# A change to a kernel

A Trainium2 kernel in Tile. Each change is traced through the code before it is run; then its result is given, and at the end why.

## The inputs

The reference program's inputs, by name, type and shape:

~~~text
x: float32 [128, 128, 128, 1]
L0_tok_w1: float32 [8, 8, 1, 64]
L0_tok_g1: float32 [64]
L0_tok_b1: float32 [64]
L0_tok_m1: float32 [64]
L0_tok_v1: float32 [64]
L0_tok_w2: float32 [4, 4, 64, 256]
L0_tok_g2: float32 [256]
L0_tok_b2: float32 [256]
L0_tok_m2: float32 [256]
L0_tok_v2: float32 [256]
L0_attn_Wq: float32 [256, 256]
L0_attn_Wk: float32 [256, 256]
L0_attn_Wv: float32 [256, 256]
L0_attn_w_mlp: float32 [32]
L0_attn_b_mlp: float32 [1]
L0_ffn_norm_w: float32 [256]
L0_ffn_router_w: float32 [4, 256]
L0_ffn_router_b: float32 [4]
L0_ffn_qkv_w: float32 [4, 192, 64]
L0_ffn_proj_w: float32 [4, 64, 64]
L0_ffn_proj_b: float32 [4, 64]
L0_ffn_out_w: float32 [256, 256]
L1_attn_Wq: float32 [256, 256]
L1_attn_bq: float32 [256]
L1_attn_Wk: float32 [256, 256]
L1_attn_bk: float32 [256]
L1_attn_Wv: float32 [256, 256]
L1_attn_bv: float32 [256]
L1_ffn_gate_w: float32 [256, 8]
L1_ffn_gate_b: float32 [8]
L1_ffn_w1: float32 [8, 256, 1024]
L1_ffn_b1: float32 [8, 1024]
L1_ffn_w2: float32 [8, 1024, 256]
L1_ffn_b2: float32 [8, 256]
~~~

## The kernel

This version passes the check below. Parts that the changes do not touch are left out, as marked.

~~~python
from contextlib import ExitStack
import numpy as np
# ... lines 3 to 8 stand in the diff
I32 = mybir.dt.int32
AF = mybir.ActivationFunctionType
ALU = mybir.AluOpType
AX = mybir.AxisListType
PSUM = bass.MemoryType.PSUM
DRAM = bass.MemoryType.DRAM
P = 128
B = 128
T = 64
D = 256
LN_EPS = 1e-5
BN_EPS = 1e-3
E, CAP, F = 8, 1280, 1024
BLK = 256
NBLK = (B * T + E * (BLK - 1)) // BLK
NTILE = NBLK * BLK // P
class Ctx:
    def __init__(self, tc, const):
        nc = tc.nc
# ... lines 28 to 34 stand in the diff
        self.nhalf = const.tile([P, T], F32, name="nhalf")
        nc.vector.memset(self.nhalf, -0.5)
        self.zero = const.tile([P, 8], F32, name="zero")
        nc.vector.memset(self.zero, 0.0)
def bcast(ap, axis, n):
    v = ap.unsqueeze(axis)
    shape = list(v.shape)
    shape[axis] = n
    return v.to_broadcast(shape)
def tokenizer(c, x, w1, bn1, w2, bn2):
    tc, nc, h2 = c.tc, c.nc, c.h2
    with (
        tc.tile_pool(name="tw", bufs=1) as wp,
        tc.tile_pool(name="tx", bufs=3) as xp,
        tc.tile_pool(name="ta", bufs=6) as ap_,
        tc.tile_pool(name="tp1", bufs=3, space=PSUM) as ps1,
        tc.tile_pool(name="tp2", bufs=4, space=PSUM) as ps2,
# ... lines 52 to 77 left out
            xt = xp.tile([P, 8, B], F32, tag="xt", name="xt")
# ... lines 79 to 122 left out
def relu_attention(c, wqkv, wmlp, bmlp):
    tc, nc, h2 = c.tc, c.nc, c.h2
    NB = 16
    NP = NB // 2
    with (
        tc.tile_pool(name="aw", bufs=1) as wp,
        tc.tile_pool(name="an", bufs=2) as np_,
        tc.tile_pool(name="ab", bufs=2) as bp,
        tc.tile_pool(name="aat", bufs=1) as atp,
        tc.tile_pool(name="amv", bufs=3) as mvp,
        tc.tile_pool(name="amg", bufs=5) as mgp,
        tc.tile_pool(name="ae", bufs=3) as ep,
        tc.tile_pool(name="aps", bufs=2, space=PSUM) as pss,
        tc.tile_pool(name="apc", bufs=2, space=PSUM) as psc,
        tc.tile_pool(name="apq", bufs=3, space=PSUM) as psq,
        tc.tile_pool(name="apt", bufs=1, space=PSUM) as pst,
# ... lines 139 to 159 left out
            def __init__(self, b0):
                self.b0, self.p0 = b0, b0 // 2
                self.pc, self.q, self.ps = {}, {}, {}
            def statistics(self, half):
                if half == 0:
                    self.st = np_.tile([P, NP, 6], F32, tag="st", name="st")
                    self.mv = np_.tile([P, NP, 2], F32, tag="mv", name="mv")
# ... lines 167 to 170 left out
                self.rs = rs = np_.tile([P, NP], F32, tag="rs", name="rs")
                self.nb = nb = np_.tile([P, NP], F32, tag="nb", name="nb")
# ... lines 173 to 177 left out
            def normal(self, n):
                if n == 0:
                    self.xn = np_.tile([P, NP, D], F32, tag="xn", name="xn", bufs=1)
                i = slice(n, n + 1)
                nc.scalar.activation(
                    self.xn[:, n], h2[:, self.p0 + n], AF.Identity, bias=self.nb[:, i], scale=self.rs[:, i]
                )
            def transpose(self, i):
                if i == 0:
                    self.xT = bp.tile([P, 2, NP, P], F32, tag="xT", name="xT")
                self.ps["x", i] = pt = psq.tile([P, 2, 2, P], F32, tag="pq", name="pt")
                for fc in range(2):
                    for n in range(2):
                        nc.tensor.transpose(
                            pt[:, fc, n], self.xn[:, 2 * i + n, fc * P : fc * P + P], c.ident
                        )
# ... lines 194 to 283 left out
            def __init__(self, blk, q0):
                self.blk, self.q0, self.parts, self.m = blk, q0, {}, {}
                self.pc = blk.pc.pop(q0)
                self.pq = self.pc[:, : 2 * NB * 8].rearrange("p (c i t) -> p c i t", c=2, i=NB)
                self.q = blk.q.pop(q0)
            def begin(self):
                self.sc = pss.tile([P, 8, T], F32, tag="sc", name="sc")
                nc.tensor.matmul(self.sc, c.ident, bcast(self.blk.kb, 1, 8), start=True, stop=False)
# ... lines 292 to 324 left out
            def transpose(self):
                self.pt = pt = pst.tile([P, 8, 64], F32, tag="pt", name="pt")
                rows = c.ident.rearrange("p (a b r) -> p b a r", b=2, r=32)
                for j in range(8):
                    for par in range(2):
                        nc.tensor.matmul(
                            pt[par * 64 : par * 64 + 64, j], self.e[:, j], rows[:, par], start=True, stop=True
                        )
# ... lines 333 to 335 left out
                    blk.at = atp.tile([P, 64, T], F32, tag="at", name="at")
                nc.scalar.copy(blk.at[:, :, q0 : q0 + 8], self.pt.rearrange("p q c -> p c q"))
        blocks = [Block(b0) for b0 in range(0, B, NB)]
        work = {}
        def at(n, place, *steps):
            work.setdefault((max(n, 0), place if n >= 0 else "first"), []).extend(steps)
# ... lines 342 to 462 left out
def expert_attention(c, hd, normw, wr, br, wqkv, wvT, wproj, bproj, wout):
# ... lines 464 to 468 left out
        tc.tile_pool(name="fw", bufs=1) as wp,
        tc.tile_pool(name="fb", bufs=3) as bp,
        tc.tile_pool(name="fn", bufs=2) as np_,
        tc.tile_pool(name="fv", bufs=3) as vp,
        tc.tile_pool(name="fe", bufs=4) as ep,
        tc.tile_pool(name="fps", bufs=2, space=PSUM) as pss,
        tc.tile_pool(name="fpq", bufs=4, space=PSUM) as psq,
    ):
# ... lines 477 to 487 left out
        wv = wp.tile([32, 8, 64], F32, name="wv")
# ... lines 489 to 495 left out
        one = wp.tile([P, NB], F32, name="one")
# ... lines 497 to 511 left out
        pb = psq.tile([4, D], F32, tag="pq", name="pb")
        for fc in range(2):
# ... lines 514 to 524 left out
            def __init__(self, p0):
                self.p0, self.gT = p0, gTs[p0 // NB % 3]
            def statistics(self, n0):
                if n0 == 0:
                    self.mv = np_.tile([P, NB, 2], F32, tag="mv", name="mv")
                    self.st = np_.tile([P, NB, 6], F32, tag="st", name="st")
# ... lines 531 to 534 left out
                self.rs = rs = np_.tile([P, NB], F32, tag="rs", name="rs")
                self.ra = ra = np_.tile([P, NB], F32, tag="ra", name="ra")
                self.mr = mr = np_.tile([P, NB], F32, tag="mr", name="mr")
# ... lines 538 to 548 left out
            def normal(self, n):
                if n == 0:
                    self.xn = np_.tile([P, NB, D], F32, tag="xn", name="xn")
                hn, i, g = h2[:, self.p0 + n, :], slice(n, n + 1), nc.gpsimd
                g.tensor_scalar(
                    self.xn[:, n, :], hn, self.mv[:, n, 0:1], self.ra[:, i], ALU.subtract, ALU.mult
                )
                g.tensor_scalar(hn, hn, self.rs[:, i], self.mr[:, i], ALU.mult, ALU.subtract)
            def transpose(self, fc):
                self.pt = psq.tile([P, NB, P], F32, tag="pq", name="ptx")
                for n in range(NB):
                    nc.tensor.transpose(self.pt[:, n], self.xn[:, n, fc * P : fc * P + P], c.ident)
# ... lines 561 to 590 left out
            def __init__(self, p, blk):
                self.p, self.n, self.blk = p, p % NB, blk
                self.xT = blk.xT[:, :, p % NB, :]
                self.e, self.sm, self.pT = {}, {}, {}
                self.qk = vp.tile([P, 4, 2, 2, P], F32, tag="qk", name="qk", bufs=2)
                self.v = vp.tile([P, 4, 2, D], F32, tag="v", name="v")
# ... lines 597 to 694 left out
        blocks = [Block(p0) for p0 in range(0, NP, NB)]
        work = {}
        def at(n, place, f, *a):
            key = (n, place) if n >= 0 else "first"
            work.setdefault(key, []).append(lambda: f(*a))
# ... lines 700 to 721 left out
        with tc.manual_schedule():
# ... lines 723 to 726 left out
            for p in range(NP):
# ... lines 728 to 758 left out
                old, cur = cur, new
            for x in range(2):
                old.transposed(x)
            old.mixed()
# ... lines 763 to 769 stand in the diff
        tc.tile_pool(name="lw", bufs=1) as wp,
        tc.tile_pool(name="lg", bufs=2) as gp,
        tc.tile_pool(name="lh", bufs=1) as hp,
# ... lines 773 to 782 stand in the diff
        nc.scalar.dma_start(bs, bqk.partition_broadcast(P))
        bvs = wp.tile([P, 32], F32, name="bvs")
        nc.scalar.dma_start(bvs, bv)
        wgs = wp.tile([P, 4, 32], F32, name="wgs")
        nc.gpsimd.memset(wgs, 0.0)
# ... lines 788 to 790 left out
        ones = wp.tile([P, P], F32, name="ones")
# ... lines 792 to 794 left out
        for hh in range(2):
            nc.gpsimd.memset(share[hh * 64 : hh * 64 + 64, hh * 64 : hh * 64 + 64], 1.0 / 64)
        class Group:
            def __init__(self, g):
# ... lines 799 to 811 stand in the diff
            def factors(self):
                mean, var = self.mv[:, :, 0], self.mv[:, :, 1]
                nc.gpsimd.tensor_scalar_add(self.rs, var, LN_EPS)
                nc.gpsimd.tensor_tensor(self.rs, self.rs, c.nhalf[:, 0:NG], ALU.pow)
# ... lines 816 to 832 stand in the diff
                self.n, self.groups = n, groups
# ... lines 834 to 839 stand in the diff
                return self.groups[i // NG].xT[:, fc, i % NG, :]
            def queries_keys(self, i):
                self.pq = pq = psp.tile([P, 2 * D], F32, tag="pp", name="pq")
# ... lines 843 to 852 left out
                pv = psp.tile([P, 2, D], F32, tag="pp", name="pv")
# ... lines 854 to 862 left out
            def values_transposed(self, k):
                if k == 0:
                    self.vT = hp.tile([P, 32, B], F32, tag="vT", name="vT")
                pt = pst.tile([P, 4, B], F32, tag="pt", name="pt")
# ... lines 867 to 880 left out
            def maximum(self):
                pm = pss.tile([P, P], F32, tag="ps", name="pm")
                nc.tensor.transpose(pm, self.m[:, 0, :], c.ident)
                self.mc = hp.tile([P, 1], F32, tag="mc", name="mc")
                self.dg = hp.tile([P, P], F32, tag="dg", name="dg")
# ... lines 886 to 898 stand in the diff
            def k_max(self, hh):
# ... lines 900 to 917 stand in the diff
                    for hh in range(2):
                        r = slice(hh * 64, hh * 64 + 64)
# ... lines 920 to 925 left out
            def scores_sums(self):
                pr = pss.tile([P, 64], F32, tag="ps", name="pr")
                nc.tensor.matmul(pr, share, self.am, start=True, stop=True)
                rq = hp.tile([P, 64], F32, tag="rq", name="rq")
# ... lines 930 to 936 stand in the diff
                        nc.tensor.matmul(
                            self.po[hh][:, d, :], self.vT[r, 8 * k + d, :], self.am[r, :], start=True, stop=True
                        )
            def added(self, k):
                for hh in range(2):
                    f = hh * 32 + 8 * k
# ... lines 943 to 949 stand in the diff
            def transposed(self, k):
                pt = pst.tile([P, 4, B], F32, tag="pt", name="pt")
                for j in range(4):
                    t = 8 * k + 2 * j
                    nc.tensor.transpose(
                        pt[:, j, :], self.h[:, t : t + 2, :].rearrange("p t f -> p (t f)"), c.ident
                    )
                hT = hp.tile([P, 4, B], F32, tag=f"hT{k % 4}", name="hT")
                nc.scalar.copy(hT, pt)
                if k % 4 == 0:
# ... lines 960 to 966 stand in the diff
                        wgs[:, self.n, :],
                        self.hT[s].rearrange("p j b -> p (j b)"),
# ... lines 969 to 976 left out
        groups = [Group(g) for g in range(16)]
        heads = [Heads(n, groups[4 * n : 4 * n + 4]) for n in range(4)]
        work = {}
        def at(n, i, f, *a):
            work.setdefault((n, i), []).append(lambda: f(*a))
        for n, x in enumerate(heads):
# ... lines 983 to 986 left out
            at(m, 2, x.maximum)
            at(m, 2, x.k_max, 0)
# ... lines 989 to 997 stand in the diff
                at(m, 7 + hh, x.k_over_sum, hh, 0)
                at(m, 7 + hh, x.k_over_sum, hh, 1)
# ... lines 1000 to 1010 left out
            for k in range(4):
                at(m + 1, 8 + k, x.moments, 16 * k, 16)
            for k in range(2):
# ... lines 1014 to 1021 stand in the diff
            if g + 1 < 16:
                y = groups[g + 1]
# ... lines 1024 to 1054 stand in the diff
                    elif n == 4 and i < 4:
# ... lines 1056 to 1216 stand in the diff
        tc.tile_pool(name="ex", bufs=2) as xp,
        tc.tile_pool(name="ept", bufs=2, space=PSUM) as pst,
        tc.tile_pool(name="eph", bufs=3, space=PSUM) as psh,
        tc.tile_pool(name="epo", bufs=3, space=PSUM) as pso,
        ExitStack() as nest,
    ):
# ... lines 1223 to 1234 stand in the diff
                    c.bexp[0:1, n : n + 1],
                    engines=[EN.SP],
                    min_val=0,
                    max_val=E - 1,
                    skip_runtime_bounds_check_because=why,
                )
                nc.sync.dma_start(self.w1, w1[bass.ds(e, 1)].rearrange("o p f -> p (o f)"))
                nc.sync.dma_start(
                    self.w2, w2[bass.ds(e, 1)].rearrange("o p (c f) -> p (o c) f", f=D)
                )
                nc.sync.dma_start(
# ... lines 1246 to 1272 stand in the diff
                for r in range(2):
                    for fc in range(2):
                        nc.tensor.transpose(
                            pt[:, fc, r, :], self.xn[:, r, fc * P : fc * P + P], c.ident
                        )
                nc.vector.tensor_copy(self.xt, pt.rearrange("p c r n -> p c (r n)"))
            def hidden(self):
                self.hT = xp.tile([P, 8, BLK], F32, tag="hT", name="hT")
                for f in range(0, 8, 2):
# ... lines 1282 to 1288 left out
                    for j in range(2):
                        nc.scalar.activation(
# ... lines 1291 to 1293 left out
                            bias=self.w1[:, 2 * F + f + j : 2 * F + f + j + 1],
                        )
            def outcome(self):
                y = xp.tile([P, 2, D], F32, tag="y", name="y")
                for r in range(2):
                    po = pso.tile([P, D], F32, tag="po", name="po")
                    for f in range(8):
                        nc.tensor.matmul(
                            po, self.hT[:, f, r * P : r * P + P], self.w2[:, f, :], start=(f == 0), stop=(f == 7)
# ... lines 1303 to 1310 stand in the diff
                nc.vector.tensor_scalar(nf, y, 0.0, 0.0, ALU.mult, ALU.not_equal)
                nc.vector.tensor_scalar(a, y, 0.0, 1e4, ALU.max, ALU.min)
                nc.vector.tensor_scalar(b, y, 0.0, -1e4, ALU.min, ALU.max)
                nc.vector.tensor_add(a, a, b)
                nc.vector.copy_predicated(y, nf, a)
                nc.vector.tensor_add(y, y, self.g)
# ... lines 1317 to 1323 stand in the diff
                        bounds_check=B * T - 1,
                        oob_is_err=False,
# ... lines 1326 to 1357 stand in the diff
        relu_attention(c, a["wqkv0"], a["wmlp"], a["bmlp"])
        expert_attention(
# ... lines 1360 to 1370 stand in the diff
    o["x"] = x.transpose(2, 5, 3, 6, 4, 1, 0).reshape(16, P, 8, B)
    o["w1"] = i["L0_tok_w1"].reshape(64, 64)
    o["bn1"] = np.stack([i[f"L0_tok_{k}1"] for k in "gbmv"], axis=1)
    w2 = i["L0_tok_w2"].reshape(4, 4, 64, 8, 2, 8, 2).transpose(0, 1, 2, 4, 6, 3, 5).reshape(4, 4, 64, D)
# ... lines 1375 to 1395 left out
    o["bv1"] = np.tile(i["L1_attn_bv"].reshape(8, 32), (16, 1))
# ... lines 1397 to 1416 left out
~~~

## The check

Each version is built for the chip and then run in the instruction-level simulator with its race detector on. The run must end, and the outputs must be finite and agree with the reference within bounds. A version can fail by a data race, a semaphore race, a deadlock, NaN or inf, wrong values, a read of memory that it has not written, or a refusal by the build. The simulator fills memory that was never written with NaN and refuses most reads of bytes that still belong to an earlier tile. Tile gives a tile its slot at its first write; tiles of one tag take their slots in the order in which the code first writes them, while other ready work may be reordered; a deadlock over slots is found when the kernel is built. The race detector takes semaphore waits and drains, with what follows from them, as order. Queue order serves between TensorE's matmuls and transposes, except in the row-tile case below; on another engine it does not order a compute instruction's write after an earlier compute instruction's read, whatever the distance. It also counts as data races, when nothing orders them, two engines on one PSUM bank and 32-partition quadrant, reads included; two matmuls from different row tiles of one tiling mode into one bank and quadrant; and two Pool instructions in which different Q7 cores both read or both write the same 16 partitions, the cores being counted from each operand's start partition. A wait on an engine's compute instruction covers its earlier compute instructions. Most reads of SBUF or PSUM bytes last written under another tensor's name are refused, padding included.

## Change 1, to the kernel above

~~~diff
--- before.py
+++ after.py
@@ -3,6 +3,7 @@
 import concourse.bass as bass
 import concourse.tile as tile
 from concourse import mybir
+from concourse.bass_types import dram_disjoint_views
 from concourse.masks import make_identity
 from concourse._compat import with_exitstack
 F32 = mybir.dt.float32
@@ -28,7 +29,6 @@
         self.tc, self.nc = tc, nc
         self.rin = const.tile([P, NTILE], I32, name="rin")
         self.rout = const.tile([P, NTILE], I32, name="rout")
-        self.rgf = const.tile([P, NTILE], F32, name="rgf")
         self.bexp = const.tile([P, NBLK + 1], I32, name="bexp")
         self.ident = const.tile([P, P], F32, name="ident")
         make_identity(nc, self.ident)
@@ -763,7 +763,7 @@
             do((NP, "ACT"))
             old.output()
         assert not work
-def linear_attention(c, hd, out, lgs, sth, wqk, bqk, wv, bv, wgb):
+def linear_attention(c, hd, hx, out, lgs, sth, wqk, bqk, wv, bv, wgb):
     tc, nc = c.tc, c.nc
     NG = 4
     with (
@@ -773,10 +773,10 @@
         tc.tile_pool(name="lpp", bufs=3, space=PSUM) as psp,
         tc.tile_pool(name="lpt", bufs=2, space=PSUM) as pst,
         tc.tile_pool(name="lps", bufs=1, space=PSUM) as pss,
-        tc.tile_pool(name="lpo", bufs=1, space=PSUM) as pso,
+        tc.tile_pool(name="lpo", bufs=2, space=PSUM) as pso,
     ):
         w = wp.tile([P, 2, 2 * D], F32, name="w")
-        nc.sync.dma_start(w, wqk.rearrange("(c p) n -> p c n", p=P))
+        nc.scalar.dma_start(w, wqk.rearrange("(c p) n -> p c n", p=P))
         wvs = wp.tile([P, 2, D], F32, name="wvs")
         nc.scalar.dma_start(wvs, wv.rearrange("(c p) n -> p c n", p=P))
         bs = wp.tile([P, 2 * D], F32, name="bs")
@@ -799,13 +799,13 @@
                 self.g = g
             def load(self):
                 g = self.g
-                self.x = gp.tile([P, NG, D], F32, tag="x", name="x", bufs=3)
-                (nc.sync if g % 2 else nc.scalar).dma_start(self.x, hd[:, g * NG : g * NG + NG, :])
+                self.x = gp.tile([P, NG, D], F32, tag="x", name="x", bufs=4)
+                nc.sync.dma_start(self.x, hd[:, g * NG : g * NG + NG, :])
             def statistics(self, j):
                 if j == 0:
-                    self.mv = gp.tile([P, NG, 2], F32, tag="mv", name="mv", bufs=3)
-                    self.rs = gp.tile([P, NG], F32, tag="rs", name="rs", bufs=3)
-                    self.nb = gp.tile([P, NG], F32, tag="nb", name="nb", bufs=3)
+                    self.mv = gp.tile([P, NG, 2], F32, tag="mv", name="mv", bufs=4)
+                    self.rs = gp.tile([P, NG], F32, tag="rs", name="rs", bufs=4)
+                    self.nb = gp.tile([P, NG], F32, tag="nb", name="nb", bufs=4)
                 st = gp.tile([P, 6], F32, tag="st", name="st")
                 nc.vector.bn_stats(st, self.x[:, j, :])
                 nc.vector.bn_aggr(self.mv[:, j, :], st)
@@ -816,17 +816,15 @@
                 nc.gpsimd.tensor_mul(self.nb, mean, self.rs)
                 nc.gpsimd.tensor_sub(self.nb, c.zero[:, 0:NG], self.nb)
             def normal(self, j):
-                if j == 0:
-                    self.xn = gp.tile([P, NG, D], F32, tag="xn", name="xn")
                 nc.scalar.activation(
-                    self.xn[:, j], self.x[:, j], AF.Identity, bias=self.nb[:, j : j + 1], scale=self.rs[:, j : j + 1]
+                    self.x[:, j], self.x[:, j], AF.Identity, bias=self.nb[:, j : j + 1], scale=self.rs[:, j : j + 1]
                 )
             def transpose(self):
                 self.xT = xT = gp.tile([P, 2, NG, B], F32, tag="xT", name="xT", bufs=5)
                 for fc in range(2):
                     pt = pst.tile([P, NG, B], F32, tag="pt", name="pt")
                     for j in range(NG):
-                        nc.tensor.transpose(pt[:, j, :], self.xn[:, j, fc * P : fc * P + P], c.ident)
+                        nc.tensor.transpose(pt[:, j, :], self.x[:, j, fc * P : fc * P + P], c.ident)
                     nc.scalar.copy(xT[:, fc], pt)
         class Heads:
             def __init__(self, n, groups):
@@ -834,6 +832,7 @@
             def begin(self):
                 self.qk = hp.tile([P, 2, 32, P], F32, tag="qk", name="qk", bufs=2)
                 self.q, self.k = self.qk[:, 0], self.qk[:, 1]
+            def load(self):
                 self.h = hp.tile([P, T, 64], F32, tag="h", name="h", bufs=2)
                 nc.sync.dma_start(self.h, hd[:, :, self.n * 64 : self.n * 64 + 64])
             def features(self, i, fc):
@@ -886,13 +885,11 @@
                 nc.vector.tensor_reduce(self.mc, pm, AX.X, ALU.max)
                 nc.vector.tensor_scalar_mul(self.dg, c.ident, self.mc)
             def spread(self):
-                pb = pss.tile([P, P], F32, tag="ps", name="pb")
-                nc.tensor.matmul(pb, ones, self.dg, start=True, stop=True)
-                self.pb = hp.tile([P, P], F32, tag="pb", name="pb")
-                nc.scalar.copy(self.pb, pb)
+                self.pb = pss.tile([P, P], F32, tag="ps", name="pb")
+                nc.tensor.matmul(self.pb, ones, self.dg, start=True, stop=True)
             def q_less(self, n):
                 x = self.q[:, 8 * n : 8 * n + 8]
-                nc.gpsimd.tensor_sub(x, x, bcast(self.pb, 1, 8))
+                nc.vector.tensor_sub(x, x, bcast(self.pb, 1, 8))
             def q_exp(self, n):
                 x = self.q[:, 16 * n : 16 * n + 16]
                 nc.scalar.activation(x, x, AF.Exp)
@@ -900,18 +897,19 @@
                 if hh == 0:
                     self.ks = hp.tile([P, 2, 32], F32, tag="ks", name="ks")
                 nc.vector.tensor_reduce(self.ks[:, hh], self.k[:, :, hh * 64 : hh * 64 + 64], AX.X, ALU.max)
-            def k_less(self, hh):
-                x = self.k[:, :, hh * 64 : hh * 64 + 64]
-                nc.vector.tensor_sub(x, x, bcast(self.ks[:, hh], 2, 64))
+            def k_less(self, hh, n):
+                x = self.k[:, 16 * n : 16 * n + 16, hh * 64 : hh * 64 + 64]
+                nc.gpsimd.tensor_sub(x, x, bcast(self.ks[:, hh, 16 * n : 16 * n + 16], 2, 64))
             def k_exp(self, hh):
                 x = self.k[:, :, hh * 64 : hh * 64 + 64]
                 nc.scalar.activation(x, x, AF.Exp)
             def k_sum(self, hh):
                 nc.vector.tensor_reduce(self.ks[:, hh], self.k[:, :, hh * 64 : hh * 64 + 64], AX.X, ALU.add)
                 nc.vector.reciprocal(self.ks[:, hh], self.ks[:, hh])
-            def k_over_sum(self, hh, n, eng=None):
+            def k_over_sum(self, hh, n):
+                eng = nc.vector if self.n == 3 and hh == 1 else nc.gpsimd
                 x = self.k[:, 16 * n : 16 * n + 16, hh * 64 : hh * 64 + 64]
-                (eng or nc.gpsimd).tensor_mul(x, x, bcast(self.ks[:, hh, 16 * n : 16 * n + 16], 2, 64))
+                eng.tensor_mul(x, x, bcast(self.ks[:, hh, 16 * n : 16 * n + 16], 2, 64))
             def scores(self):
                 self.pa = pss.tile([P, 64], F32, tag="ps", name="pa")
                 for d in range(32):
@@ -930,7 +928,8 @@
                 nc.vector.reciprocal(rq, pr)
                 nc.vector.tensor_mul(self.am, self.am, rq)
             def mixed(self, k):
-                self.po = [pso.tile([P, 8, 64], F32, tag=f"po{hh}", name="po") for hh in range(2)]
+                pool, tag = (psp, "pp") if self.n == 3 and k % 2 else (pso, "po")
+                self.po = [pool.tile([P, 8, 64], F32, tag=tag, name="po") for hh in range(2)]
                 for d in range(8):
                     for hh in range(2):
                         r = slice(hh * 64, hh * 64 + 64)
@@ -943,7 +942,8 @@
                     o = self.h[:, :, f : f + 8]
                     nc.vector.tensor_add(o, o, self.po[hh].rearrange("p d n -> p n d"))
             def written(self):
-                nc.sync.dma_start(out[:, :, self.n * 64 : self.n * 64 + 64], self.h)
+                for y in (hx, out):
+                    nc.sync.dma_start(y[:, :, self.n * 64 : self.n * 64 + 64], self.h)
             def moments(self, n0, n):
                 for i in range(n0, n0 + n):
                     nc.vector.bn_stats(sth[:, i, self.n, :], self.h[:, i, :])
@@ -960,7 +960,7 @@
                     self.hT = []
                 self.hT.append(hT)
             def gates(self, x):
-                self.pg = pss.tile([P, 4, B], F32, tag="ps", name="pg")
+                self.pg = pso.tile([P, 4, B], F32, tag="po", name="pg")
                 for s in range(4):
                     nc.tensor.matmul(
                         self.pg[s * 32 : s * 32 + 32].rearrange("p j b -> p (j b)"),
@@ -989,9 +989,9 @@
             at(m, 3, x.spread)
             at(m, 3, x.k_max, 1)
             for i in range(4):
+                at(m, 3 + i // 2, x.k_less, i // 2, i % 2)
                 at(m, 4 + i // 2, x.q_less, i)
             for hh in range(2):
-                at(m, 4 + hh, x.k_less, hh)
                 at(m, 5 + hh, x.k_exp, hh)
                 at(m, 6 + hh, x.q_exp, hh)
                 at(m, 6 + hh, x.k_sum, hh)
@@ -1014,8 +1014,8 @@
                 at(m + 1, 4 + 4 * k, x.gates, k)
                 at(m + 1, 5 + 4 * k, x.gates_added, k)
         def prepare(g, i):
-            if g + 2 < 16:
-                y = groups[g + 2]
+            if g + 3 < 16:
+                y = groups[g + 3]
                 y.statistics(i)
                 if i == 3:
                     y.factors()
@@ -1024,31 +1024,33 @@
                 y.normal(i)
                 if i == 3:
                     y.transpose()
-            if i == 3 and g + 4 < 16:
-                groups[g + 4].load()
+            if i == 3 and g + 5 < 16:
+                groups[g + 5].load()
         with tc.manual_schedule():
+            for g in range(4):
+                groups[g].load()
             for g in range(3):
-                groups[g].load()
-            heads[0].begin()
-            for g in range(2):
                 for i in range(NG):
                     groups[g].statistics(i)
                 groups[g].factors()
-            for i in range(NG):
-                groups[0].normal(i)
-            groups[0].transpose()
-            groups[3].load()
+                if g == 0:
+                    for i in range(NG):
+                        groups[0].normal(i)
+                    groups[0].transpose()
+            groups[4].load()
             for n in range(6):
                 x = heads[n] if n < 4 else None
-                if 0 < n < 4:
+                if x:
                     x.begin()
                 for i in range(16):
                     if x:
                         x.queries_keys(i)
+                        prepare(4 * n + i // NG, i % NG)
+                        if i == 8:
+                            x.load()
                     for step in work.pop((n, i), ()):
                         step()
                     if x:
-                        prepare(4 * n + i // NG, i % NG)
                         x.queries_keys_kept(i)
                         if n < 3 and i in (6, 7, 8, 10, 11, 12, 14, 15):
                             x.values((6, 7, 8, 10, 11, 12, 14, 15).index(i))
@@ -1056,161 +1058,156 @@
                         heads[3].values(2 * i)
                         heads[3].values(2 * i + 1)
         assert not work
-def route(c, lgs, sth, wg, bg):
-    tc, nc = c.tc, c.nc
-    with tc.tile_pool(name="mr", bufs=1) as rp:
-        bgs = rp.tile([P, E], F32, name="bgs")
-        nc.sync.dma_start(bgs, bg.partition_broadcast(P))
-        wgs = rp.tile([P, 2, E], F32, name="wgs")
+class Routing:
+    def __init__(self, c, gp, wg, bg):
+        nc = c.nc
+        self.lgs = gp.tile([P, 2, 4, B], F32, name="lgs")
+        self.sth = gp.tile([P, T, 4, 6], F32, name="sth")
+        self.bgs = gp.tile([P, E], F32, name="bgs")
+        nc.sync.dma_start(self.bgs, bg.partition_broadcast(P))
+        wgs = gp.tile([P, 2, E], F32, name="wgs")
         nc.sync.dma_start(wgs, wg.rearrange("(c p) e -> p c e", p=P))
-        with (
-            tc.tile_pool(name="mn", bufs=2) as np_,
-            tc.tile_pool(name="mg", bufs=1) as gp,
-            tc.tile_pool(name="mgp", bufs=1, space=PSUM) as gpp,
-        ):
-            ones = gp.tile([P, P], F32, name="ones")
-            nc.gpsimd.memset(ones, 1.0)
+        self.ones = gp.tile([P, P], F32, name="ones")
+        nc.gpsimd.memset(self.ones, 1.0)
+        self.wsum = gp.tile([P, E], F32, name="wsum")
+        with c.tc.tile_pool(name="gw", bufs=1, space=PSUM) as gpp:
             pw = gpp.tile([P, E], F32, name="pw")
             for fc in range(2):
-                nc.tensor.matmul(pw, ones, wgs[:, fc, :], start=(fc == 0), stop=(fc == 1))
-            wsum = gp.tile([P, E], F32, name="wsum")
-            nc.vector.tensor_copy(wsum, pw)
-            def g8(name):
-                return gp.tile([P, T, E], F32, name=name)
-            def g1(name):
-                return gp.tile([P, T], F32, name=name)
-            def steps(name, pattern, shape, base=0, rows=0):
-                t = gp.tile(shape, F32, name=name)
-                nc.gpsimd.iota(
-                    t, pattern, base=base, channel_multiplier=rows, allow_small_or_imprecise_dtypes=True
+                nc.tensor.matmul(pw, self.ones, wgs[:, fc, :], start=(fc == 0), stop=(fc == 1))
+            nc.vector.tensor_copy(self.wsum, pw)
+        def steps(name, pattern, shape, base=0, rows=0):
+            t = gp.tile(shape, F32, name=name)
+            nc.gpsimd.iota(
+                t, pattern, base=base, channel_multiplier=rows, allow_small_or_imprecise_dtypes=True
+            )
+            return t
+        self.ten = steps("ten", [[-1, E]], [P, E], base=E)
+        self.blk = steps("blk", [[1, NBLK]], [P, NBLK])
+        self.step = steps("step", [[BLK, CAP // BLK]], [P, CAP // BLK])
+        self.lo = steps("lo", [[1, P]], [P, P])
+        self.token = steps("token", [[1, T]], [P, T], base=1, rows=T)
+        self.before = gp.tile([P, P], F32, name="before")
+        nc.gpsimd.memset(self.before, 1.0)
+        nc.gpsimd.affine_select(
+            self.before, self.before, [[1, P]], ALU.is_gt, 0.0, base=0, channel_multiplier=-1
+        )
+        self.one = gp.tile([P, T], F32, name="one")
+        nc.vector.memset(self.one, 1.0)
+def inverse_root(c, x, y, t):
+    nc = c.nc
+    xi, yi = x.bitcast(I32), y.bitcast(I32)
+    nc.vector.tensor_single_scalar(yi, xi, 1, ALU.arith_shift_right)
+    nc.vector.tensor_scalar(yi, yi, -1, 0x5F3759DF, ALU.mult, ALU.add)
+    for _ in range(4):
+        nc.vector.tensor_mul(t, y, y)
+        nc.vector.tensor_mul(t, t, x)
+        nc.vector.tensor_scalar(t, t, -0.5, 1.5, ALU.mult, ALU.add)
+        nc.vector.tensor_mul(y, y, t)
+def route(c, k, gfd):
+    tc, nc = c.tc, c.nc
+    with (
+        tc.tile_pool(name="mg", bufs=1) as gp,
+        tc.tile_pool(name="mn", bufs=2) as np_,
+        tc.tile_pool(name="mgp", bufs=1, space=PSUM) as gpp,
+    ):
+        def g8(name):
+            return gp.tile([P, T, E], F32, name=name)
+        def g1(name):
+            return gp.tile([P, T], F32, name=name)
+        pb, oh, cs, dev, sq = g8("pb"), g8("oh"), g8("cs"), g8("dev"), g8("sq")
+        mean, rs, var, m, gf, pos = (g1(n) for n in ("mean", "rs", "var", "m", "gf", "pos"))
+        parts = k.sth.rearrange("p t n (s k) -> p t (n s) k", k=3)
+        nc.vector.tensor_reduce(mean, parts[:, :, :, 1], AX.X, ALU.add)
+        nc.vector.tensor_scalar_mul(mean, mean, 1.0 / 8)
+        nc.vector.tensor_sub(dev, parts[:, :, :, 1], bcast(mean, 2, 8))
+        nc.vector.tensor_mul(sq, dev, dev)
+        nc.vector.tensor_reduce(m, sq, AX.X, ALU.add)
+        nc.vector.tensor_reduce(var, parts[:, :, :, 2], AX.X, ALU.add)
+        nc.vector.tensor_scalar(m, m, 1.0 / 8, LN_EPS, ALU.mult, ALU.add)
+        nc.vector.tensor_scalar_mul(var, var, 1.0 / D)
+        nc.vector.tensor_add(var, var, m)
+        inverse_root(c, var, rs, m)
+        pl = gpp.tile([P, 2, 4, 4, 32], F32, name="pl")
+        for x in range(2):
+            for j in range(4):
+                nc.tensor.transpose(pl[:, x, j].rearrange("p s n -> p (s n)"), k.lgs[:, x, j, :], c.ident)
+        nc.vector.tensor_mul(dev, bcast(k.wsum, 1, T), bcast(mean, 2, E))
+        for x in range(2):
+            ts = slice(x * 32, x * 32 + 32)
+            o, i = (y[:, ts, :].rearrange("p (s j n) e -> p j s (n e)", s=4, j=4) for y in (pb, dev))
+            for j in range(4):
+                nc.vector.tensor_sub(o[:, j], pl[:, x, j, :, 0 : 2 * E], i[:, j])
+        nc.vector.tensor_mul(pb, pb, bcast(rs, 2, E))
+        nc.vector.tensor_add(pb, pb, bcast(k.bgs, 1, T))
+        nc.vector.tensor_reduce(m, pb, AX.X, ALU.max)
+        nc.vector.tensor_sub(pb, pb, bcast(m, 2, E))
+        nc.scalar.activation(sq, pb, AF.Exp)
+        nc.vector.scalar_tensor_tensor(oh, pb, 0.0, bcast(k.ten, 1, T), ALU.is_ge, ALU.mult)
+        nc.vector.tensor_reduce(m, oh, AX.X, ALU.max)
+        nc.vector.tensor_tensor(oh, bcast(k.ten, 1, T), bcast(m, 2, E), ALU.is_equal)
+        for e in range(E):
+            nc.vector.tensor_tensor_scan(cs[:, :, e], k.one, oh[:, :, e], 0.0, ALU.mult, ALU.add)
+        pp = gpp.tile([P, 2, E], F32, name="pp")
+        nc.tensor.matmul(pp[:, 0], k.before, cs[:, T - 1, :], start=True, stop=True)
+        nc.tensor.matmul(pp[:, 1], k.ones, cs[:, T - 1, :], start=True, stop=True)
+        nc.vector.tensor_reduce(gf, sq, AX.X, ALU.add)
+        nc.vector.reciprocal(gf, gf)
+        nc.scalar.dma_start(gfd.rearrange("(p t) o -> p (t o)", p=P), gf)
+        NF = CAP // BLK
+        full = gp.tile([P, NF, E], F32, name="full")
+        nblk, end, first = (gp.tile([P, E], F32, name=n) for n in ("nblk", "end", "first"))
+        past = gp.tile([P, NBLK, E], F32, name="past")
+        be = gp.tile([P, NBLK + 1], F32, name="be")
+        nc.vector.tensor_tensor(full, bcast(pp[:, 1], 1, NF), bcast(k.step, 2, E), ALU.is_gt)
+        nc.vector.tensor_reduce(nblk, full.rearrange("p n e -> p e n"), AX.X, ALU.add)
+        nc.vector.tensor_tensor_scan(end, k.one[:, 0:E], nblk, 0.0, ALU.mult, ALU.add)
+        nc.vector.tensor_sub(first, end, nblk)
+        nc.vector.tensor_scalar_mul(first, first, float(BLK))
+        nc.vector.tensor_add(cs, cs, bcast(pp[:, 0], 1, T))
+        nc.vector.scalar_tensor_tensor(oh, cs, float(CAP), oh, ALU.is_le, ALU.mult)
+        nc.vector.tensor_add(cs, cs, bcast(first, 1, T))
+        nc.vector.tensor_mul(cs, cs, oh)
+        nc.vector.tensor_reduce(pos, cs, AX.X, ALU.add)
+        row = gp.tile([P, 3, T], I32, name="row")
+        at = gp.tile([P, 2, T], F32, name="at")
+        nc.vector.tensor_scalar_add(row[:, 0], pos, -1.0)
+        nc.vector.tensor_single_scalar(row[:, 1], row[:, 0], 7, ALU.arith_shift_right)
+        nc.vector.tensor_single_scalar(row[:, 2], row[:, 0], P - 1, ALU.bitwise_and)
+        nc.vector.tensor_copy(at, row[:, 1:3])
+        pi = gpp.tile([P, NTILE], F32, name="pi")
+        NQ = 8
+        for t0 in range(0, T, T // NQ):
+            ts = slice(t0, t0 + T // NQ)
+            lh = np_.tile([P, T // NQ, P], F32, tag="lh", name="lh")
+            hv = np_.tile([P, T // NQ, NTILE], F32, tag="hv", name="hv")
+            nc.vector.tensor_tensor(
+                lh, bcast(k.lo, 1, T // NQ), bcast(at[:, 1, ts], 2, P), ALU.is_equal
+            )
+            for i in range(T // NQ):
+                t = slice(t0 + i, t0 + i + 1)
+                nc.vector.tensor_scalar(
+                    hv[:, i], k.lo[:, 0:NTILE], at[:, 0, t], k.token[:, t], ALU.is_equal, ALU.mult
                 )
-                return t
-            ten = steps("ten", [[0, T], [-1, E]], [P, T, E], base=E)
-            blk = steps("blk", [[1, NBLK], [0, E]], [P, NBLK, E])
-            step = steps("step", [[BLK, CAP // BLK], [0, E]], [P, CAP // BLK, E])
-            lo = steps("lo", [[1, P]], [P, P])
-            token = steps("token", [[1, T]], [P, T], base=1, rows=T)
-            pb, oh, cs, ex = g8("pb"), g8("oh"), g8("cs"), g8("ex")
-            m, gf, pos, kept = g1("m"), g1("gf"), g1("pos"), g1("kept")
-            parts = sth.rearrange("p t n (s k) -> p t (n s) k", k=3)
-            dev, sq = g8("dev"), g8("sq")
-            mean, rs, var = g1("mean"), g1("rs"), g1("var")
-            nc.vector.tensor_reduce(mean, parts[:, :, :, 1], AX.X, ALU.add)
-            nc.vector.tensor_scalar_mul(mean, mean, 1.0 / 8)
-            nc.vector.tensor_sub(dev, parts[:, :, :, 1], bcast(mean, 2, 8))
-            nc.vector.tensor_mul(sq, dev, dev)
-            nc.vector.tensor_reduce(rs, sq, AX.X, ALU.add)
-            nc.vector.tensor_reduce(var, parts[:, :, :, 2], AX.X, ALU.add)
-            nc.vector.tensor_scalar(rs, rs, 1.0 / 8, LN_EPS, ALU.mult, ALU.add)
-            nc.vector.tensor_scalar_mul(var, var, 1.0 / D)
-            nc.vector.tensor_add(rs, rs, var)
-            nc.gpsimd.tensor_tensor(rs, rs, c.nhalf, ALU.pow)
-            pl = gpp.tile([P, 2, 4, 4, 32], F32, name="pl")
-            for x in range(2):
-                for j in range(4):
-                    nc.tensor.transpose(pl[:, x, j].rearrange("p s n -> p (s n)"), lgs[:, x, j, :], c.ident)
-            nc.vector.tensor_mul(dev, bcast(wsum, 1, T), bcast(mean, 2, E))
-            for x in range(2):
-                ts = slice(x * 32, x * 32 + 32)
-                o, i = (
-                    y[:, ts, :].rearrange("p (s j n) e -> p j s (n e)", s=4, j=4) for y in (pb, dev)
-                )
-                for j in range(4):
-                    nc.vector.tensor_sub(o[:, j], pl[:, x, j, :, 0 : 2 * E], i[:, j])
-            nc.vector.tensor_mul(pb, pb, bcast(rs, 2, E))
-            nc.vector.tensor_add(pb, pb, bcast(bgs, 1, T))
-            nc.vector.tensor_reduce(m, pb, AX.X, ALU.max)
-            nc.vector.tensor_sub(pb, pb, bcast(m, 2, E))
-            nc.scalar.activation(pb, pb, AF.Exp)
-            nc.vector.tensor_reduce(m, pb, AX.X, ALU.add)
-            nc.vector.reciprocal(m, m)
-            nc.vector.tensor_mul(pb, pb, bcast(m, 2, E))
-            nc.vector.tensor_reduce(gf, pb, AX.X, ALU.max)
-            nc.vector.tensor_tensor(oh, pb, bcast(gf, 2, E), ALU.is_equal)
-            nc.vector.tensor_mul(oh, oh, ten)
-            nc.vector.tensor_reduce(m, oh, AX.X, ALU.max)
-            nc.vector.tensor_tensor(oh, ten, bcast(m, 2, E), ALU.is_equal)
-            one = g1("one")
-            nc.vector.memset(one, 1.0)
-            for e in range(E):
-                nc.vector.tensor_tensor_scan(cs[:, :, e], one, oh[:, :, e], 0.0, ALU.mult, ALU.add)
-            before = gp.tile([P, P], F32, name="before")
-            nc.gpsimd.memset(before, 1.0)
-            nc.gpsimd.affine_select(
-                before, before, [[1, P]], ALU.is_gt, 0.0, base=0, channel_multiplier=-1
-            )
-            pp = gpp.tile([P, 2, E], F32, name="pp")
-            nc.tensor.matmul(pp[:, 0], before, cs[:, T - 1, :], start=True, stop=True)
-            nc.tensor.matmul(pp[:, 1], ones, cs[:, T - 1, :], start=True, stop=True)
-            full = gp.tile([P, CAP // BLK, E], F32, name="full")
-            nblk = gp.tile([P, E], F32, name="nblk")
-            end = gp.tile([P, E], F32, name="end")
-            first = gp.tile([P, E], F32, name="first")
-            past = gp.tile([P, NBLK, E], F32, name="past")
-            be = gp.tile([P, NBLK + 1], F32, name="be")
-            nc.vector.tensor_tensor(full, bcast(pp[:, 1], 1, CAP // BLK), step, ALU.is_gt)
-            nc.vector.tensor_reduce(nblk, full.rearrange("p n e -> p e n"), AX.X, ALU.add)
-            nc.vector.tensor_tensor_scan(end, one[:, 0:E], nblk, 0.0, ALU.mult, ALU.add)
-            nc.vector.tensor_tensor(past, blk, bcast(end, 1, NBLK), ALU.is_ge)
-            nc.vector.tensor_reduce(be[:, 0:NBLK], past, AX.X, ALU.add)
-            nc.vector.tensor_scalar_min(be[:, 0:NBLK], be[:, 0:NBLK], float(E - 1))
-            nc.vector.tensor_copy(be[:, NBLK : NBLK + 1], end[:, E - 1 : E])
-            nc.vector.tensor_copy(c.bexp, be)
-            nc.vector.tensor_sub(first, end, nblk)
-            nc.vector.tensor_scalar_mul(first, first, float(BLK))
-            nc.vector.tensor_add(cs, cs, bcast(pp[:, 0], 1, T))
-            nc.vector.tensor_mul(cs, cs, oh)
-            nc.vector.tensor_reduce(pos, cs, AX.X, ALU.add)
-            nc.vector.tensor_scalar(kept, pos, float(CAP), None, ALU.is_le)
-            nc.vector.tensor_mul(ex, oh, bcast(first, 1, T))
-            nc.vector.tensor_reduce(m, ex, AX.X, ALU.add)
-            nc.vector.tensor_add(pos, pos, m)
-            nc.vector.tensor_mul(pos, pos, kept)
-            nc.vector.tensor_scalar_add(pos, pos, -1.0)
-            row = gp.tile([P, 3, T], I32, name="row")
-            at = gp.tile([P, 2, T], F32, name="at")
-            nc.vector.tensor_copy(row[:, 0], pos)
-            nc.vector.tensor_single_scalar(row[:, 1], row[:, 0], 7, ALU.arith_shift_right)
-            nc.vector.tensor_single_scalar(row[:, 2], row[:, 0], P - 1, ALU.bitwise_and)
-            nc.vector.tensor_copy(at, row[:, 1:3])
-            pi = gpp.tile([P, 2, NTILE], F32, name="pi")
-            NQ = 4
-            for t0 in range(0, T, T // NQ):
-                ts = slice(t0, t0 + T // NQ)
-                lh = np_.tile([P, T // NQ, P], F32, tag="lh", name="lh")
-                hh = np_.tile([P, T // NQ, NTILE], F32, tag="hh", name="hh")
-                hv = np_.tile([P, T // NQ, 2, NTILE], F32, tag="hv", name="hv")
-                nc.vector.tensor_tensor(
-                    hh, bcast(lo[:, 0:NTILE], 1, T // NQ), bcast(at[:, 0, ts], 2, NTILE), ALU.is_equal
-                )
-                nc.vector.tensor_tensor(
-                    lh, bcast(lo, 1, T // NQ), bcast(at[:, 1, ts], 2, P), ALU.is_equal
-                )
-                nc.gpsimd.tensor_mul(hv[:, :, 0], hh, bcast(token[:, ts], 2, NTILE))
-                for i in range(T // NQ):
-                    nc.scalar.activation(
-                        hv[:, i, 1], hh[:, i], AF.Copy, scale=gf[:, t0 + i : t0 + i + 1]
-                    )
-                for i in range(T // NQ):
-                    nc.tensor.matmul(
-                        pi,
-                        lh[:, i],
-                        hv[:, i],
-                        start=(t0 + i == 0),
-                        stop=(t0 + i == T - 1),
-                    )
-            id1 = gp.tile([P, NTILE], F32, name="id1")
-            off = gp.tile([P, NTILE], F32, name="off")
-            nc.vector.tensor_copy(id1, pi[:, 0])
-            nc.vector.tensor_copy(c.rgf, pi[:, 1])
-            nc.vector.tensor_scalar(c.rin, id1, -1.0, 0.0, ALU.add, ALU.max)
-            nc.vector.tensor_scalar(off, id1, 0.0, float(2 * B * T), ALU.is_equal, ALU.mult)
-            nc.vector.tensor_add(off, off, id1)
-            nc.vector.tensor_scalar_add(c.rout, off, -1.0)
-def experts(c, out, w1, w2, b2):
+            for i in range(T // NQ):
+                nc.tensor.matmul(pi, lh[:, i], hv[:, i], start=(t0 + i == 0), stop=(t0 + i == T - 1))
+            if t0 == 0:
+                nc.vector.tensor_tensor(past, bcast(k.blk, 2, E), bcast(end, 1, NBLK), ALU.is_ge)
+                nc.vector.tensor_reduce(be[:, 0:NBLK], past, AX.X, ALU.add)
+                nc.vector.tensor_scalar_min(be[:, 0:NBLK], be[:, 0:NBLK], float(E - 1))
+                nc.vector.tensor_copy(be[:, NBLK : NBLK + 1], end[:, E - 1 : E])
+                nc.vector.tensor_copy(c.bexp, be)
+        id1 = gp.tile([P, NTILE], F32, name="id1")
+        off = gp.tile([P, NTILE], F32, name="off")
+        nc.vector.tensor_scalar(c.rin, pi, -1.0, 0.0, ALU.add, ALU.max)
+        nc.vector.tensor_copy(id1, pi)
+        nc.vector.tensor_scalar(off, id1, 0.0, float(2 * B * T), ALU.is_equal, ALU.mult)
+        nc.vector.tensor_add(off, off, id1)
+        nc.vector.tensor_scalar_add(c.rout, off, -1.0)
+def experts(c, hx, gfd, out, w1, w2, b2):
     tc, nc = c.tc, c.nc
     EN = mybir.EngineType
-    rows = out.rearrange("b t f -> (b t) f")
+    hrows = hx.rearrange("b t f -> (b t) f")
+    views = dram_disjoint_views(out.rearrange("b t f -> (b t) f"), NTILE)
     why = "an expert's number, from a sum of at most 8 and capped at 7"
     with (
         tc.tile_pool(name="ew", bufs=1) as wp,
@@ -1223,12 +1220,19 @@
         def ring(n, shape, name):
             return [wp.tile(shape, F32, name=f"{name}{i}") for i in range(n)]
         w1r, w2r, b2r = ring(3, [P, 2 * F + 8], "w1s"), ring(3, [P, 8, D], "w2s"), ring(3, [P, D], "b2s")
-        gr, xnr, xtr = ring(4, [P, 2, D], "g"), ring(2, [P, 2, D], "xn"), ring(2, [P, 2, BLK], "xt")
+        gr, gfr, xnr, xtr = (
+            ring(4, [P, 2, D], "g"),
+            ring(4, [P, 2], "gf"),
+            ring(2, [P, 2, D], "xn"),
+            ring(2, [P, 2, BLK], "xt"),
+        )
+        mvr = ring(2, [P, 2, 2], "mv")
         class Block:
             def __init__(self, n):
                 self.n = n
                 self.w1, self.w2, self.b2 = (x[n % 3] for x in (w1r, w2r, b2r))
-                self.g, self.xn, self.xt = gr[n % 4], xnr[n % 2], xtr[n % 2]
+                self.g, self.gf, self.mv = gr[n % 4], gfr[n % 4], mvr[n % 2]
+                self.xn, self.xt = xnr[n % 2], xtr[n % 2]
             def load(self):
                 n = self.n
                 e = nc.values_load(
@@ -1246,27 +1250,33 @@
                     self.b2, b2[bass.ds(e, 1)].rearrange("o f -> (o f)").partition_broadcast(P)
                 )
             def gather(self):
-                for r in range(2):
-                    i = 2 * self.n + r
-                    nc.gpsimd.indirect_dma_start(
-                        out=self.g[:, r, :],
-                        out_offset=None,
-                        in_=rows,
-                        in_offset=bass.IndirectOffsetOnAxis(ap=c.rin[:, i : i + 1], axis=0),
-                    )
-            def normal(self):
-                mv = xp.tile([P, 2, 2], F32, tag="mv", name="mv")
-                rs = xp.tile([P, 2], F32, tag="rs", name="rs")
+                for src, dst in ((hrows, self.g), (gfd, self.gf)):
+                    for r in range(2):
+                        i = 2 * self.n + r
+                        nc.gpsimd.indirect_dma_start(
+                            out=dst[:, r] if dst is self.g else dst[:, r : r + 1],
+                            out_offset=None,
+                            in_=src,
+                            in_offset=bass.IndirectOffsetOnAxis(ap=c.rin[:, i : i + 1], axis=0),
+                        )
+            def moments(self):
                 st = xp.tile([P, 2, 6], F32, tag="st", name="st")
                 for r in range(2):
                     nc.vector.bn_stats(st[:, r, :], self.g[:, r, :])
                 for r in range(2):
-                    nc.vector.bn_aggr(mv[:, r, :], st[:, r, :])
-                nc.gpsimd.tensor_scalar_add(rs, mv[:, :, 1], LN_EPS)
+                    nc.vector.bn_aggr(self.mv[:, r, :], st[:, r, :])
+                rs = self.mv[:, :, 1]
+                nc.gpsimd.tensor_scalar_add(rs, rs, LN_EPS)
                 nc.gpsimd.tensor_tensor(rs, rs, c.nhalf[:, 0:2], ALU.pow)
+            def normal(self):
                 for r in range(2):
                     nc.vector.tensor_scalar(
-                        self.xn[:, r, :], self.g[:, r, :], mv[:, r, 0:1], rs[:, r : r + 1], ALU.subtract, ALU.mult
+                        self.xn[:, r, :],
+                        self.g[:, r, :],
+                        self.mv[:, r, 0:1],
+                        self.mv[:, r, 1:2],
+                        ALU.subtract,
+                        ALU.mult,
                     )
             def transpose(self):
                 pt = pst.tile([P, 2, 2, P], F32, tag="pt", name="pt")
@@ -1303,8 +1313,7 @@
                         )
                     nc.vector.tensor_add(y[:, r, :], po, self.b2)
                 for r in range(2):
-                    i = 2 * self.n + r
-                    nc.scalar.activation(y[:, r, :], y[:, r, :], AF.Copy, scale=c.rgf[:, i : i + 1])
+                    nc.scalar.activation(y[:, r, :], y[:, r, :], AF.Copy, scale=self.gf[:, r : r + 1])
                 nf = xp.tile([P, 2, D], I32, tag="nf", name="nf")
                 a = xp.tile([P, 2, D], F32, tag="a", name="a")
                 b = xp.tile([P, 2, D], F32, tag="b", name="b")
@@ -1317,7 +1326,7 @@
                 for r in range(2):
                     i = 2 * self.n + r
                     nc.gpsimd.indirect_dma_start(
-                        out=rows,
+                        out=views[i],
                         out_offset=bass.IndirectOffsetOnAxis(ap=c.rout[:, i : i + 1], axis=0),
                         in_=y[:, r, :],
                         in_offset=None,
@@ -1326,32 +1335,40 @@
                     )
         count = nc.values_load(c.bexp[0:1, NBLK : NBLK + 1])
         blocks = [Block(n) for n in range(NBLK)]
-        for n in range(2):
-            blocks[n].load()
-        for n in range(3):
-            blocks[n].gather()
-        for n in range(2):
-            blocks[n].normal()
-        blocks[0].transpose()
+        with tc.manual_schedule():
+            for n in range(2):
+                blocks[n].load()
+            for n in range(3):
+                blocks[n].gather()
+                if n < 2:
+                    blocks[n].moments()
+            for n in range(2):
+                blocks[n].normal()
+                if n == 0:
+                    blocks[0].transpose()
         for n, cur in enumerate(blocks):
             if n >= CAP // BLK:
                 nest.enter_context(tc.If(count > n))
-            if n + 2 < NBLK:
-                blocks[n + 2].load()
-            cur.hidden()
-            if n + 1 < NBLK:
-                blocks[n + 1].transpose()
-            if n + 2 < NBLK:
-                blocks[n + 2].normal()
-            if n + 3 < NBLK:
-                blocks[n + 3].gather()
-            cur.outcome()
+            with tc.manual_schedule():
+                if n + 2 < NBLK:
+                    blocks[n + 2].load()
+                    blocks[n + 2].moments()
+                if n + 3 < NBLK:
+                    blocks[n + 3].gather()
+                cur.hidden()
+                if n + 2 < NBLK:
+                    blocks[n + 2].normal()
+                if n + 1 < NBLK:
+                    blocks[n + 1].transpose()
+                cur.outcome()
 @with_exitstack
 def vit_tower(ctx: ExitStack, tc: tile.TileContext, a, out):
     const = ctx.enter_context(tc.tile_pool(name="const", bufs=1))
     dram = ctx.enter_context(tc.tile_pool(name="dram", bufs=1, space=DRAM))
     c = Ctx(tc, const)
     hd = dram.tile([B, T, D], F32, name="hd")
+    hx = dram.tile([B, T, D], F32, name="hx")
+    gfd = dram.tile([B * T, 1], F32, name="gfd")
     with tc.tile_pool(name="stream", bufs=1) as sp:
         c.h2 = sp.tile([P, B // 2, D], F32, name="h2")
         tokenizer(c, a["x"], a["w1"], a["bn1"], a["w2"], a["bn2"])
@@ -1360,11 +1377,10 @@
             c, hd, a["normw"], a["wr"], a["br"], a["wqkvf"], a["wvf"], a["wproj"], a["bproj"], a["wout"]
         )
     with tc.tile_pool(name="gate", bufs=1) as gp:
-        lgs = gp.tile([P, 2, 4, B], F32, name="lgs")
-        sth = gp.tile([P, T, 4, 6], F32, name="sth")
-        linear_attention(c, hd, out, lgs, sth, a["wqk1"], a["bqk1"], a["wv1"], a["bv1"], a["wg"])
-        route(c, lgs, sth, a["wg"], a["bg"])
-    experts(c, out, a["we1"], a["we2"], a["be2"])
+        k = Routing(c, gp, a["wg"], a["bg"])
+        linear_attention(c, hd, hx, out, k.lgs, k.sth, a["wqk1"], a["bqk1"], a["wv1"], a["bv1"], a["wg"])
+        route(c, k, gfd)
+    experts(c, hx, gfd, out, a["we1"], a["we2"], a["be2"])
 def layout(**i):
     o = {}
     x = i["x"].reshape(B // 2, 2, 16, 8, 8, 2, 8)
~~~

### Trace

1. Hunks in order.
- Import `dram_disjoint_views`; `c.rgf` goes.
- `linear_attention` gains `hx`; pool `lpo` goes from tags `po0`/`po1` with one buffer each to tag `po` with two; `w` loads from the scalar queue.
- `Group`: `x`, `mv`, `rs`, `nb` get 4 buffers, `xn` goes and the normal is in place; every load is on sync.
- `Heads.load` leaves `begin` and runs at `i == 8`. `pb` stays in PSUM, `q_less` goes to vector, `k_less` to gpsimd in halves, `k_over_sum` partly to vector. `mixed` uses `pp` for head 3 with odd k; `pg` moves to `po`; `written` has two DMAs.
- `prepare` runs one group further ahead and before the steps.
- `Routing` builds constants early; `route` is rewritten, gate values going through `gfd`.
- `experts` gathers from `hx` and `gfd`, scatters to `views[i]`, splits `moments` from `normal`, and uses manual schedules.

2. PSUM in `linear_attention`: `lpp` 3, `lpt` 2, `lps` 1, `lpo` 2 make 8 banks, as before. `pg` is [P,4,128] fp32, 2 KiB, and a `po` tile is 8*64*4 = 2 KiB. The `gw` pool closes before these open. In `route`, `pl` takes 4 KiB (2 banks), `pp` 1, `pi` 78*4 = 312 bytes, 1 bank. All fit.

3. SBUF: `x` adds 4 KiB and `xn` frees 8, `pb` frees 512 bytes; `Routing` adds three 512-byte squares and some short rows, about 2.5 KiB. The net is a decrease.

4. Do the `x` slots turn over? Loads 0 to 3 take four slots. Group 0 is normalised and transposed, then `groups[4].load()` takes its slot. At `prepare(0, 3)` group 1 is normalised and transposed, then load 5 takes its slot. Middle: `prepare(6, 3)` transposes 7 and loads 11, and 11 mod 4 = 7 mod 4. Last load is 15 at g = 10. Statistics of g+3 need a load issued at `prepare(g-2)`; for g = 0 and 1 groups 3 and 4 come from the preamble. `rs` and `nb` live from g+3 to g+1, three live of four. The in-place normal follows the statistics, and the transposes read it afterwards.

5. `xT` has five buffers. At head n, i = 15, group 4n+4 is written, reusing group 4n-1's slot, whose head's values ended in the previous n. For head 3, values run at n = 4, i < 4, but no group is left to transpose (g+1 < 16). Holds.

6. Does the moved h load block the sync queue in a circle? `h` has two buffers. Head 2 loads at (2,8), while head 0's `moments` run at (2,8) to (2,11), so the load waits for vector work written later. Behind it on sync comes the load of group 15 at (2,11), whose statistics come at `prepare(12)`, in n = 3. Group 14 was loaded at (2,7), ahead of the wait. The moments need only head 0's own `h`. The old load stood at (2,0), so the new place waits for strictly less. The call of `written` is in left-out lines; moving the load later puts no store of an older head behind it. First use of head 2's `h` is `added` in n = 3. No cycle.

7. `pb` in the single `ps` bank: written at step 3, read by `q_less` at 4, 4, 5, 5. The printed users of `ps` are `pm` at step 2, then `pa` and `pr`; `scores` needs `k_over_sum` of step 8. `gates` at step 4 would have collided in order, but it now writes `po`. VectorE with one PSUM and one SBUF input is legal: the Trainium skill's PSUM page forbids only a second PSUM tensor input.

8. Can `pg` and `mixed` lock over two `po` slots? Gates stand at 4 and 8, their additions at 5 and 9. `mixed` needs `am` after scores and sums, which follow step 8, so two steps are required after it. The exact calls are left out; on the dependencies shown they come no earlier than about 9 to 11. For head 3 the odd pair takes two of three `pp` slots in n = 4, when no `pq` is made. A small doubt stays.

9. `k_less`: `k_max(0)` at 2, `k_max(1)` at 3; halves of hh 0 at 3, hh 1 at 4, `k_exp` at 5 and 6. The registration of `k_max, 1` precedes the loop. GpSimd has SBUF operands only, and every core stays on its own partitions.

10. `inverse_root`: for x near 1 the shift gives 0x1FC00000, about 5.3e8; times -1 plus 1.597e9 gives about 1.06e9. VectorE computes in fp32, so the error is up to some 64 or 128 units of the bits, negligible for a seed with a few per cent error. Four Newton steps take it to fp32 rounding. `m` is scratch, its earlier value already added into `var`.

11. Routing values: `pb` minus its maximum is exactly 0 at the maximum, so `is_ge` 0 marks it; `ten` 8..1 breaks ties to the first expert. `gf` = 1/sum of exp, the maximum's probability. `cs` gets `pp[:, 0]`, then `oh` is cut by `cs <= 1280`, then `first` is added; a dropped token sums to 0 and gives -1. The row is then -1 >> 7 = -1, matching no `lo`. `pp[:, 1]` is counted before any change to `cs`. Shapes: `full` [P,5,8], `past` [P,39,8]. `hv` takes two fp32 [P,1] scalars from SBUF, legal. `pi` receives 64 matmuls, start at t = 0, stop at 63, and nothing else uses its bank.

12. `gfd` row p*64+t matches `token` minus 1. It is written whole by `gf`, then gathered with `c.rin`, at least 0 and at most 8191. `hx` is written by four column strips of `written`, all 256 columns.

13. Expert rings. Prologue: gathers 0, 1, 2, moments 0, 1, normals 0, 1. n = 0: moments(2) reads gather 2 and writes `mv[0]`, whose reader normal(0) precedes; gather 3 fills slot 3. n = 4: gather 7 fills slot 3, last used by block 3, while block 4 reads slot 0. normal(6) writes `xn[0]` after transpose(4) at n = 3; transpose(5) reads `xn[1]`. n = 38: no loads or gathers, outcome only. `gf` follows the ring of `g`. The pow runs in place in `mv[:, :, 1]`, written by `bn_aggr` and read by `normal`.

14. Are scatters ordered after the plain stores to `out`? Empty slots have index 16383, beyond 8191, and real rows are unique, so scatters do not meet each other. Gathers no longer read `out`. Against `written`'s stores, order depends on how a view is tracked against `out`; the Trainium skill says that DMAs are not ordered without the completion semaphore. The helper's name promises disjointness among the views, and nothing printed shows that the base is dropped.

15. Weighing: no certain fault. The riskiest new access is the scatter to `views[i]`, a possible data race with `written`; reuse of slots is closed by `groups[g + 5].load()` after `y.transpose()`, and the `hx` split closes gather against scatter. The forecast is a pass, with a race on `out` or a slot deadlock as the remaining risks.

Verdict before the run: it passes the check (chance of passing: 73 in 100).

### Result

The version passed the check. It also gave the right result on a Trainium2 chip.

## Why change 1 passed

A near version deadlocked:

~~~text
DeadlockException: Deadlock detected!
Tile pg_24634 (needed by I-24635, InstMatmult from kernel.py::965) is waiting for a slot of tag 'ps' of pool 'lps' (bufs=1); all of that tag's slots are held by pb_24602.
Tile x_24731 (needed by I-24732, InstDMACopy from kernel.py::803) is waiting for a slot of tag 'x' (without tag= or offset=, a tile's tag is its name) of pool 'lg' (bufs=4); all of that tag's slots are held by x_24150, x_24298, x_24453, x_24593.
If the tiles on a line above must be live at the same time, raise bufs= for their tag or give some of them another tag.
  line 1429, in kernel: with tile.TileContext(nc) as tc:
~~~

From that version to this one:

~~~diff
--- before.py
+++ after.py
@@ -961,5 +961,5 @@
                 self.hT.append(hT)
             def gates(self, x):
-                self.pg = pss.tile([P, 4, B], F32, tag="ps", name="pg")
+                self.pg = pso.tile([P, 4, B], F32, tag="po", name="pg")
                 for s in range(4):
                     nc.tensor.matmul(
~~~

The tightest place is tag `ps` in pool `lps`, which has one buffer. `spread` now leaves `self.pb = pss.tile([P, P], F32, tag="ps", name="pb")` in PSUM. The last of four `q_less` calls, two in step 4 and two in step 5, releases it. The earlier kernel copied `pb` to SBUF at once.

An older head's first `gates` also falls in step 4, through `at(m + 1, 4 + 4 * k, x.gates, k)`, since its `m + 1` is the next head's `m`. That last relation is likely, because the line setting `m` is left out.

The near version gave `pg` tag `ps`. Its message names `pg_24634` waiting while `pb_24602` holds the slot. Under the manual schedule, the last two `q_less` calls, which would free `pb`, likely stand on VectorE behind the older head's `gates_added` of step 5, which needs the blocked `gates`, so the wait closes on itself. The `x_24731` line is likely a consequence: work that frees `x` slots stands behind the blocked matmul.

The deciding line is `self.pg = pso.tile([P, 4, B], F32, tag="po", name="pg")`. Pool `lpo` has two buffers, and the banks remain 3+2+1+2 = 8. The rule, that a tile waits while all its tag's slots are held, comes from the message. The near version yields no program for a chip. This version passed both the simulator and the chip.

The trace in hindsight. Step 7 decided it: `pb` lives through steps 4 and 5, and "it now writes `po`" removes the collision. Step 15 ranked the scatter as the riskiest access instead of this slot.

Step 13 is false where it says "n = 38: no loads or gathers, outcome only": `cur.hidden()` also runs there. Nothing else depends on it.

Steps 6 and 8 rest on left-out lines for `m` and for when `mixed` runs. The result settles step 8's doubt about the two `po` slots. It also settles step 14's doubt for the checker: its detector found no race between the stores to `out` and the scatters to `views[i]`. The correct chip result shows no harm there, but proves no order.

To carry over. When a change keeps a PSUM tile alive in a one-buffer tag instead of copying it out, list every other tile of that tag written between its first write and its last read, including those of an older pipelined stage in the same step.
